# A change to a kernel

A Trainium2 kernel in Tile for eight cores. Each change is traced through the code before it is run; then its result is given, and at the end why.

## The inputs

From the reference program:

~~~python
kernel_name = 'mk_seq_postln_d1_jaxref_r8_39df27'
_drawn_inputs = setup_float32
def setup_float32(seed: int=0):
    np.random.seed(seed)
    _w = jnp.asarray
    def _L0_attn_setup():
        import jax, jax.numpy as jnp
        import numpy as np
        D_MODEL = 128
        NUM_HEADS = 16
        D_K = D_MODEL // NUM_HEADS
        ROPE_THETA = 10000.0
        def _apply_rope(t):
            S, dk = (t.shape[-2], t.shape[-1])
            inv_freq = 1.0 / ROPE_THETA ** (jnp.arange(0, dk, 2) / dk)
            angles = jnp.outer(jnp.arange(S), inv_freq)
            cos = jnp.repeat(jnp.cos(angles), 2, axis=-1).astype(t.dtype)
            sin = jnp.repeat(jnp.sin(angles), 2, axis=-1).astype(t.dtype)
            t_even = t[..., 0::2]
            t_odd = t[..., 1::2]
            t_rot = jnp.stack([-t_odd, t_even], axis=-1).reshape(t.shape)
            return t * cos + t_rot * sin
        key = jax.random.key(0)
        kx, kq, kk, kv, ko = jax.random.split(key, 5)
        B, S = (4, 256)
        std = (2.0 / (D_MODEL + D_MODEL)) ** 0.5
        def w(k):
            return jax.random.truncated_normal(k, -3.0, 3.0, (D_MODEL, D_MODEL), jnp.float32) * std
        return {'x': jax.random.normal(kx, (B, S, D_MODEL), jnp.float32), 'Wq': w(kq), 'Wk': w(kk), 'Wv': w(kv), 'Wo': w(ko)}
    _L0_attn_in = _L0_attn_setup()
    def _L0_ffn_setup():
        import jax, jax.numpy as jnp
        import numpy as np
        B, S, H, E, F = (2, 256, 128, 8, 512)
        key = jax.random.key(0)
        k1, k2, k3, k4 = jax.random.split(key, 4)
        h = jax.random.normal(k1, (B, S, H), dtype=jnp.float32)
        Wr = jax.random.normal(k2, (H, E), dtype=jnp.float32) / np.sqrt(H)
        W1 = jax.random.normal(k3, (E, H, F), dtype=jnp.float32) / np.sqrt(H)
        W2 = jax.random.normal(k4, (E, F, H), dtype=jnp.float32) / np.sqrt(F)
        return {'h': h, 'Wr': Wr, 'W1': W1, 'W2': W2}
    _L0_ffn_in = _L0_ffn_setup()
    _d = {'L0_attn_x': _L0_attn_in['x'], 'L0_attn_Wq': _L0_attn_in['Wq'], 'L0_attn_Wk': _L0_attn_in['Wk'], 'L0_attn_Wv': _L0_attn_in['Wv'], 'L0_attn_Wo': _L0_attn_in['Wo'], 'L0_ffn_Wr': _L0_ffn_in['Wr'], 'L0_ffn_W1': _L0_ffn_in['W1'], 'L0_ffn_W2': _L0_ffn_in['W2']}
    _x0 = _d['L0_attn_x']
    _d['L0_attn_x'] = jax.random.normal(jax.random.fold_in(jax.random.key(0), 1), (4, 1024, 128), dtype=_x0.dtype)
    del _x0
    return _d
def setup_float32(seed=0):
    import zlib
    import numpy as np
    out = dict(_drawn_inputs(seed))
    spreads = {}
    factors = {}
    for name, (base, spread) in spreads.items():
        noise = np.random.default_rng([zlib.crc32(name.encode()), seed]).standard_normal(out[name].shape)
        drawn = base * np.exp(spread * noise) if base else spread * noise
        out[name] = jnp.asarray(drawn.astype(out[name].dtype))
    for name, factor in factors.items():
        out[name] = (out[name] * factor).astype(out[name].dtype)
    return out
def setup_inputs():
    return {k: jnp.asarray(v).astype(jnp.bfloat16) for k, v in setup_float32(0).items()}
~~~

## The kernel

This version passes the check below. Lines that stand in the diff are not repeated here, as marked.

~~~python
import numpy as np
import ml_dtypes
# ... lines 3 to 50 stand in the diff
        tc.sbuf_pool(name="pp", bufs=4) as ppool,
        tc.psum_pool(name="psS", bufs=2) as psS,
        tc.psum_pool(name="psO", bufs=1) as psO,
        tc.psum_pool(name="psH", bufs=2) as psH,
        tc.psum_pool(name="psY", bufs=1) as psY,
# ... lines 56 to 306 stand in the diff
        ) as cc:
            for t in range(4):
                cc.remote_dma_broadcast_einops(
                    every[t][:], ot[t][:], remote_sem=cc.sems[t], repeat="R p f -> S p R f"
                )
# ... lines 312 to 317 stand in the diff
~~~

## The check

Each version is built for the chip and then run in the instruction-level simulator with its race detector on. The run must end, and the outputs must be finite and agree with the reference within bounds. A version can fail by a data race, a semaphore race, a deadlock, NaN or inf, wrong values, a read of memory that it has not written, or a refusal by the build. The simulator fills memory that was never written with NaN and refuses most reads of bytes that still belong to an earlier tile. Tile gives a tile its slot at its first write; tiles of one tag take their slots in the order in which the code first writes them, while other ready work may be reordered; a deadlock over slots is found when the kernel is built.

## Change 1, to the kernel above

~~~diff
--- before.py
+++ after.py
@@ -3,48 +3,50 @@
 from concourse import bass, mybir
 F32 = mybir.dt.float32
 BF = mybir.dt.bfloat16
-U32 = mybir.dt.uint32
+I32 = mybir.dt.int32
 A = mybir.AluOpType
 ACT = mybir.ActivationFunctionType
 X = mybir.AxisListType.X
+ET = mybir.EngineType
 S, D, H, DK, E, F = 1024, 128, 16, 8, 8, 512
 EPS = 1e-5
+SC = float(1.0 / np.sqrt(DK))
+BOUND = 60.0
+BOUND_BITS = int(np.float32(BOUND / SC).view(np.int32))
+NEG = -1e30
 def input_shard_spec():
     return {"L0_attn_x": (("core_a", "core_b"), None, None)}
 def _tables():
+    b = ml_dtypes.bfloat16
     inv = 1.0 / 10000.0 ** (np.arange(0, DK, 2) / DK)
     ang = np.outer(np.arange(S), inv)
-    cos = np.repeat(np.cos(ang), 2, axis=-1)
-    sin = np.repeat(np.sin(ang), 2, axis=-1)
-    cosT = np.tile(cos.T, (H, 1))
-    sinT = np.tile(sin.T, (H, 1))
-    tk = np.stack([cosT, sinT], axis=1)
+    cosT = np.tile(np.repeat(np.cos(ang), 2, axis=-1).T, (H, 1))
+    sinT = np.tile(np.repeat(np.sin(ang), 2, axis=-1).T, (H, 1))
+    rope = np.stack([np.stack([m.reshape(128, 4, 256)[:, t] for m in (cosT, sinT)], 1) for t in range(4)], 0)
     k = np.arange(128)[:, None]
     i = np.arange(64)[None, :]
-    own = np.zeros((2, 128, 2 * 512 + 64))
-    for c in range(2):
-        own[c, :, 0:512] = cosT[:, c::2]
-        own[c, :, 512:1024] = sinT[:, c::2]
-        own[c, :, 1024:1088] = np.where(2 * i + c >= k, 0.0, -1e5)
-    ident = np.eye(128)
-    hm = np.zeros((128, H, 128))
+    negm = np.stack([np.where(2 * i + c >= k, 0.0, NEG) for c in range(2)], 1)
+    q = np.arange(128)[:, None]
+    kk = np.arange(256)[None, :]
+    negq = np.stack([np.where(2 * q + c >= kk, 0.0, NEG) for c in range(2)], 1)
+    hm = np.zeros((128, H))
+    hm2 = np.zeros((128, H))
     for h in range(H):
-        hm[8 * h : 8 * h + 8, h, :] = 1.0
-    b = ml_dtypes.bfloat16
-    return tk.astype(b), own.astype(b), ident.astype(b), hm.astype(b)
+        hm[8 * h : 8 * h + 8, h] = 1.0
+        hm2[64 + h if h < 8 else h - 8, h] = 1.0
+    small = np.concatenate([np.eye(128), hm, negm.reshape(128, 128)], 1)
+    smallf = np.concatenate([np.eye(128), hm2], 1).astype(np.float32)
+    return rope.astype(b), small.astype(b), negq.astype(b), smallf
 def kernel(tc, ins, outs):
     nc = tc.nc
     x = ins["L0_attn_x"][0]
-    tk, own, ident, hm = _tables()
-    d_tk = nc.inline_tensor(tk, name="rope_k")
-    d_own = nc.inline_tensor(own, name="own_tabs")
-    d_id = nc.inline_tensor(ident, name="ident")
-    d_hm = nc.inline_tensor(hm, name="headmask")
-    d_idf = nc.inline_tensor(np.eye(128).astype(np.float32), name="identf")
-    pidp = nc.gpsimd.partition_id()
-    cpool = pidp % 2
-    pide = nc.tensor.partition_id()
-    cpe = pide % 2
+    rope, small, negq, smallf = _tables()
+    d_rope = nc.inline_tensor(rope, name="rope_tab")
+    d_small = nc.inline_tensor(small, name="small_tab")
+    d_negq = nc.inline_tensor(negq, name="negq_tab")
+    d_smallf = nc.inline_tensor(smallf, name="smallf_tab")
+    cpool = nc.gpsimd.partition_id() % 2
+    cpe = nc.tensor.partition_id() % 2
     with (
         tc.sbuf_pool(name="const", bufs=1) as cp,
         tc.sbuf_pool(name="work", bufs=2) as wp,
@@ -56,251 +58,418 @@
     ):
         x_sb = [cp.tile([128, 2, 128], BF, name=f"x_sb{t}") for t in range(4)]
         xv = x.rearrange("(t p c) d -> t p c d", t=4, c=2)
-        idb = cp.tile([128, 128], BF, name="idb")
+        smt = cp.tile([128, 272], BF, name="smt")
+        smf = cp.tile([128, 144], F32, name="smf")
         wq = cp.tile([128, 128], BF, name="wq")
         wk = cp.tile([128, 128], BF, name="wk")
         wv = cp.tile([128, 128], BF, name="wv")
         wo = cp.tile([128, 128], BF, name="wo")
         wr = cp.tile([128, E], BF, name="wr")
         wrf = cp.tile([128, E], F32, name="wrf")
-        idf = cp.tile([128, 128], F32, name="idf")
-        tkt = cp.tile([128, 2, 1024], BF, name="tkt")
-        ownt = cp.tile([128, 1088], BF, name="ownt")
-        hmt = cp.tile([128, H, 128], BF, name="hmt")
-        xo = cp.tile([128, 4, 128], BF, name="xo")
+        tab = [cp.tile([128, 2, 384], BF, name=f"tab{t}") for t in range(4)]
+        ngq = cp.tile([128, 2, 256], BF, name="ngq")
         w1 = cp.tile([128, E, 512], BF, name="w1")
         w2 = cp.tile([128, E, 4, 128], BF, name="w2")
+        idb = smt[:, 0:128]
+        hms = smt[:, 128:144]
+        idf = smf[:, 0:128]
+        hm2 = smf[:, 128:144]
         nc.sync.dma_start(out=x_sb[0][:], in_=xv[0])
         nc.scalar.dma_start(out=wk[:], in_=ins["L0_attn_Wk"][:, :])
-        nc.sync.dma_start(out=idb[:], in_=d_id[:, :])
+        nc.sync.dma_start(out=smt[:], in_=d_small[:, :])
         nc.scalar.dma_start(out=wq[:], in_=ins["L0_attn_Wq"][:, :])
-        nc.sync.dma_start(out=tkt[:], in_=d_tk[:, :, :])
-        nc.gpsimd.dma_start(
-            out=ownt[:], in_=d_own[bass.ds(cpool, 1), :, :].rearrange("o p f -> p (o f)")
-        )
+        nc.sync.dma_start(out=tab[0][:, :, 0:256], in_=d_rope[0])
         nc.sync.dma_start(out=x_sb[1][:], in_=xv[1])
+        nc.scalar.dma_start(out=wv[:], in_=ins["L0_attn_Wv"][:, :])
+        nc.sync.dma_start(out=tab[1][:, :, 0:256], in_=d_rope[1])
         nc.sync.dma_start(out=x_sb[2][:], in_=xv[2])
+        nc.sync.dma_start(out=tab[2][:, :, 0:256], in_=d_rope[2])
         nc.sync.dma_start(out=x_sb[3][:], in_=xv[3])
-        nc.scalar.dma_start(out=wv[:], in_=ins["L0_attn_Wv"][:, :])
-        nc.scalar.dma_start(out=hmt[:], in_=d_hm[:, :, :])
-        nc.gpsimd.dma_start(
-            out=xo[:],
-            in_=x.rearrange("(t p c) d -> p t c d", t=4, c=2)[:, :, bass.ds(cpool, 1), :].rearrange(
-                "p t o d -> p t (o d)"
-            ),
-        )
+        nc.sync.dma_start(out=tab[3][:, :, 0:256], in_=d_rope[3])
+        nc.sync.dma_start(out=ngq[:], in_=d_negq[:, :, :])
+        nc.sync.dma_start(out=smf[:], in_=d_smallf[:, :])
         nc.sync.dma_start(out=wo[:], in_=ins["L0_attn_Wo"][:, :])
         nc.sync.dma_start(out=wr[:], in_=ins["L0_ffn_Wr"][:, :])
-        nc.sync.dma_start(out=idf[:], in_=d_idf[:, :])
         nc.sync.dma_start(out=w1[:], in_=ins["L0_ffn_W1"].rearrange("e h f -> h e f"))
-        nc.sync.dma_start(out=w2[:], in_=ins["L0_ffn_W2"].rearrange("e (a p) h -> p e a h", p=128))
+        nc.sync.dma_start(out=w2[:], in_=ins["L0_ffn_W2"].rearrange("e (p a) h -> p e a h", a=4))
         kA = cp.tile([128, 1024], BF, name="kA")
         kB = cp.tile([128, 1024], BF, name="kB")
-        nc.gpsimd.memset(kA[64:128, :], 1.0)
-        nc.gpsimd.memset(kB[0:64, :], 1.0)
         vaug = cp.tile([128, 8, H, 9], BF, name="vaug")
-        nc.gpsimd.memset(vaug[:, :, :, 8:9], 1.0)
         pz = [cp.tile([128, H, 128], BF, name=f"pz{i}") for i in range(2)]
-        for i in range(2):
-            nc.gpsimd.memset(pz[i][:, :, 0:64], 0.0)
         wqr = cp.tile([128, 128], BF, name="wqr")
         wkr = cp.tile([128, 128], BF, name="wkr")
-        eps_t = cp.tile([128, 1], F32, name="eps_t")
         nhalf = cp.tile([128, 1], F32, name="nhalf")
-        nc.vector.memset(nhalf[:], -0.5)
-        for w, wrot in ((wk, wkr), (wq, wqr)):
-            a = w[:].rearrange("p (i two) -> p i two", two=2)
-            b = wrot[:].rearrange("p (i two) -> p i two", two=2)
-            nc.scalar.activation(b[:, :, 0:1], a[:, :, 1:2], ACT.Copy, scale=-1.0)
-            nc.scalar.activation(b[:, :, 1:2], a[:, :, 0:1], ACT.Copy)
-        nc.vector.tensor_copy(wrf[:], wr[:])
-        idbp = idb
+        e1 = cp.tile([128, 1], F32, name="e1")
+        negm = cp.tile([128, 64], BF, name="negm")
+        hmt = cp.tile([128, H, 128], BF, name="hmt")
+        dum = cp.tile([128, 512], BF, name="dum")
         xT = [cp.tile([128, 256], BF, name=f"xT{t}") for t in range(4)]
         qm = [cp.tile([128, H, 128], BF, name=f"qm{t}") for t in range(4)]
-        def setup(t):
+        am = [cp.tile([128, 3], F32, name=f"am{t}") for t in range(4)]
+        mk = [cp.tile([128, 1], F32, name=f"mk{t}") for t in range(4)]
+        flag = [cp.tile([1, 1], F32, name=f"flag{t}") for t in range(4)]
+        ot = [cp.tile([128, 128], BF, name=f"ot{t}") for t in range(4)]
+        every = [cp.tile([128, 8, 128], BF, name=f"every{t}") for t in range(4)]
+        def kq_step(t):
             pst = psH.tile([128, 2, 128], BF, name="pst", tag="h")
             for c in range(2):
-                nc.tensor.transpose(pst[:, c, :], x_sb[t][:, c, :], idbp[:])
-            nc.scalar.activation(xT[t][:].rearrange("d (n c) -> d c n", c=2), pst[:], ACT.Copy)
-            xn = xT[t][:]
-            psk = psS.tile([128, 1024], F32, name="psk", tag="s")
-            nc.tensor.matmul(psk[:, 0:256], wk[:], xn, start=True, stop=True)
-            nc.tensor.matmul(psk[:, 512:768], wkr[:], xn, start=True, stop=True)
-            t1 = wp.tile([128, 256], BF, name="t1")
-            t2 = wp.tile([128, 256], BF, name="t2")
+                nc.tensor.transpose(pst[:, c, :], x_sb[t][:, c, :], idb)
+            ev = nc.scalar.activation if t == 0 else None
+            if t == 0:
+                nc.scalar.activation(xT[t][:].rearrange("d (n c) -> d c n", c=2), pst[:], ACT.Copy)
+            else:
+                nc.vector.tensor_copy(xT[t][:].rearrange("d (n c) -> d c n", c=2), pst[:])
+        kqt = [None] * 4
+        def proj_step(t):
+            xq = xT[t][:, bass.ds(cpe, 128, step=2)]
+            p1 = psH.tile([128, 512], F32, name="p1", tag="h")
+            nc.tensor.matmul(p1[:, 0:256], wk[:], xT[t][:], start=True, stop=True)
+            nc.tensor.matmul(p1[:, 256:384], wq[:], xq, start=True, stop=True)
+            p2 = psH.tile([128, 512], F32, name="p2", tag="h")
+            nc.tensor.matmul(p2[:, 0:256], wkr[:], xT[t][:], start=True, stop=True)
+            nc.tensor.matmul(p2[:, 256:384], wqr[:], xq, start=True, stop=True)
+            t1 = wp.tile([128, 384], BF, name="t1")
+            t2 = wp.tile([128, 384], BF, name="t2")
+            nc.vector.tensor_tensor(t1[:], p1[:, 0:384], tab[t][:, 0, :], A.mult)
+            nc.vector.tensor_tensor(t2[:], p2[:, 0:384], tab[t][:, 1, :], A.mult)
+            kq = wp.tile([128, 384], BF, name="kq")
+            nc.vector.tensor_tensor(kq[:], t1[:], t2[:], A.add)
+            kqt[t] = kq
+        def amax_step(t):
+            kq = kqt[t]
+            nc.vector.tensor_reduce(
+                am[t][:], kq[:].rearrange("p (a n) -> p a n", a=3), X, A.max, apply_absolute_value=True
+            )
+            bq = wp.tile([128, 1], BF, name="bq")
+            if t == 0:
+                nc.vector.tensor_tensor(mk[t][:], am[t][:, 0:1], am[t][:, 1:2], A.max)
+            else:
+                nc.vector.scalar_tensor_tensor(
+                    mk[t][:], am[t][:, 0:1], am[t][:, 1:2], mk[t - 1][:], A.max, A.max
+                )
+            nc.vector.tensor_tensor(bq[:], mk[t][:], am[t][:, 2:3], A.mult)
+            pf = psH.tile([128, H], F32, name="pf", tag="h")
+            nc.tensor.matmul(pf[:], bq[:].broadcast_to([128, 128]), hms, start=True, stop=True)
+            return pf
+        def flag_step(t, pf):
+            nc.vector.tensor_reduce(flag[t][:], pf[0:1, :], X, A.max)
+        def copy_step(t):
+            kq = kqt[t]
             sl = slice(256 * t, 256 * t + 256)
-            nc.vector.tensor_tensor(t1[:], psk[:, 0:256], tkt[:, 0, sl], A.mult)
-            nc.vector.tensor_tensor(t2[:], psk[:, 512:768], tkt[:, 1, sl], A.mult)
-            nc.vector.tensor_tensor(kA[0:64, sl], t1[0:64, :], t2[0:64, :], A.add)
-            nc.vector.tensor_tensor(kB[64:128, sl], t1[64:128, :], t2[64:128, :], A.add)
-            psq = psS.tile([128, 1024], F32, name="psq", tag="s")
-            xq = xT[t][:, bass.ds(cpe, 128, step=2)]
-            nc.tensor.matmul(psq[:, 0:128], wq[:], xq, start=True, stop=True)
-            nc.tensor.matmul(psq[:, 512:640], wqr[:], xq, start=True, stop=True)
-            q1 = wp.tile([128, 128], BF, name="q1")
-            q2 = wp.tile([128, 128], BF, name="q2")
-            q3 = wp.tile([128, 128], BF, name="q3")
-            nc.vector.tensor_tensor(q1[:], psq[:, 0:128], ownt[:, 128 * t : 128 * t + 128], A.mult)
-            nc.vector.tensor_tensor(
-                q2[:], psq[:, 512:640], ownt[:, 512 + 128 * t : 640 + 128 * t], A.mult
+            if t == 0:
+                nc.scalar.activation(kA[0:64, sl], kq[0:64, 0:256], ACT.Copy)
+                nc.scalar.activation(kB[64:128, sl], kq[64:128, 0:256], ACT.Copy)
+            else:
+                nc.gpsimd.tensor_copy(kA[0:64, sl], kq[0:64, 0:256])
+                nc.gpsimd.tensor_copy(kB[64:128, sl], kq[64:128, 0:256])
+        def mask_step(t, half):
+            hs = slice(8 * half, 8 * half + 8)
+            eng = nc.vector if t <= 1 else nc.gpsimd
+            eng.tensor_tensor(
+                qm[t][:, hs, :], hmt[:, hs, :],
+                kqt[t][:, 256:384].unsqueeze(1).broadcast_to([128, 8, 128]), A.mult,
             )
-            nc.vector.tensor_tensor(q3[:], q1[:], q2[:], A.add)
-            eng = nc.vector if t == 0 else nc.gpsimd
-            eng.tensor_tensor(
-                qm[t][:], hmt[:], q3[:].unsqueeze(1).broadcast_to([128, H, 128]), A.mult
-            )
+        def v_step(t):
             psv = psH.tile([128, 2, H, 8], F32, name="psv", tag="h")
             for j in range(2):
                 nc.tensor.matmul(
                     psv[:, j, :, :].rearrange("p h d -> p (h d)"),
-                    xT[t][:, 128 * j : 128 * j + 128],
-                    wv[:],
-                    start=True,
-                    stop=True,
-                )
-            nc.vector.tensor_copy(vaug[:, 2 * t : 2 * t + 2, :, 0:8], psv[:])
-        negm = ownt[:, 1024:1088]
-        SC = float(1.0 / np.sqrt(DK))
-        def attn(t):
-            po = psO.tile([128, H, 9], F32, name="po", tag="o")
-            first = True
+                    xT[t][:, 128 * j : 128 * j + 128], wv[:], start=True, stop=True,
+                )
+            if t == 0:
+                nc.scalar.activation(vaug[:, 0:2, :, 0:8], psv[:], ACT.Copy)
+            else:
+                nc.vector.tensor_copy(vaug[:, 2 * t : 2 * t + 2, :, 0:8], psv[:])
+        def guard(t):
+            r = nc.values_load(
+                flag[t][0:1, 0:1].bitcast(I32), engines=[ET.PE, ET.DVE],
+                skip_runtime_bounds_check_because="any bit pattern is a valid outcome",
+            )
+            n = 256 * (t + 1)
+            with tc.If(r > BOUND_BITS, preferred_fallthrough_block=False):
+                mc = wp.tile([128, 128], F32, name="mc")
+                nc.vector.memset(mc[:], 0.0)
+                for h in range(H):
+                    kt = kA if h < 8 else kB
+                    ps = psS.tile([128, 1024], F32, name="ps", tag="s")
+                    for b0 in range(0, n, 512):
+                        nn = min(512, n - b0)
+                        last = b0 + nn == n
+                        nc.tensor.matmul(
+                            ps[:, b0 : b0 + nn], qm[t][:, h, :], kt[:, b0 : b0 + nn],
+                            start=True, stop=not last,
+                        )
+                        if last:
+                            nc.tensor.matmul(
+                                ps[:, n - 256 : n], idb, ngq[:, bass.ds(cpe, 1), :], start=False, stop=True
+                            )
+                    col = 64 + h if h < 8 else h - 8
+                    nc.vector.tensor_reduce(mc[:, col : col + 1], ps[:, 0:n], X, A.max)
+                mcb = wp.tile([128, 128], BF, name="mcb")
+                nc.vector.tensor_scalar(mcb[:], mc[:], -1.0, None, A.mult)
+                pm = psH.tile([128, 128], BF, name="pm", tag="h")
+                nc.tensor.transpose(pm[:], mcb[:], idb)
+                for h in range(H):
+                    nc.vector.scalar_tensor_tensor(
+                        qm[t][:, h, :], pm[:], hm2[:, h : h + 1], qm[t][:, h, :], A.mult, A.add
+                    )
+        chunks = []
+        for t in range(4):
             for kb in range(2 * t + 1):
                 for half in range(2):
-                    kt = kA if half == 0 else kB
-                    ps = psS.tile([128, 1024], F32, name="ps", tag="s")
-                    for g in range(2):
-                        h0 = 8 * half + 4 * g
-                        diag = kb == 2 * t
-                        o = ps[:, 512 * g : 512 * g + 512]
+                    chunks.append((t, kb, half))
+            chunks.append((t, 2 * t + 1, 2))
+        po = [None] * 4
+        pstile = {}
+        ptile = {}
+        def scores(ci):
+            t, kb, half = chunks[ci]
+            ps = psS.tile([128, 1024], F32, name="ps", tag="s")
+            ksl = slice(128 * kb, 128 * kb + 128)
+            if half < 2:
+                kt = kA if half == 0 else kB
+                diag = kb == 2 * t
+                for g in range(2):
+                    h0 = 8 * half + 4 * g
+                    o = ps[:, 512 * g : 512 * g + 512]
+                    nc.tensor.matmul(o, kt[:, ksl], qm[t][:, h0 : h0 + 4, :], start=True, stop=not diag)
+                    if diag:
                         nc.tensor.matmul(
-                            o, kt[:, 128 * kb : 128 * kb + 128], qm[t][:, h0 : h0 + 4, :],
-                            start=True, stop=not diag,
+                            o.rearrange("p (h n) -> p h n", h=4)[:, :, 0:64], idb,
+                            negm[:].unsqueeze(1).broadcast_to([128, 4, 64]), start=False, stop=True,
                         )
-                        if diag:
-                            nc.tensor.matmul(
-                                o.rearrange("p (h n) -> p h n", h=4)[:, :, 0:64],
-                                idb[:],
-                                negm.unsqueeze(1).broadcast_to([128, 4, 64]),
-                                start=False, stop=True,
-                            )
-                    p = ppool.tile([128, 8, 128], BF, name="p")
-                    nc.scalar.activation(p[:].rearrange("p h n -> p (h n)"), ps[:], ACT.Exp, scale=SC)
-                    for j in range(8):
-                        h = 8 * half + j
-                        nc.tensor.matmul(
-                            po[:, h, :], p[:, j, :], vaug[:, kb, h, :],
-                            start=first, stop=False, skip_group_check=True,
-                        )
-                        first = False
-            kb = 2 * t + 1
-            ps = psS.tile([128, 1024], F32, name="ps", tag="s")
-            for half in range(2):
-                kt = kA if half == 0 else kB
-                o = ps[:, 512 * half : 512 * half + 512]
+            else:
+                for g in range(2):
+                    kt = kA if g == 0 else kB
+                    o = ps[:, 512 * g : 512 * g + 512]
+                    nc.tensor.matmul(
+                        o, kt[:, ksl], qm[t][:, 8 * g : 8 * g + 8, 64:128], start=True, stop=False
+                    )
+                    nc.tensor.matmul(
+                        o.rearrange("p (h n) -> p h n", h=8), idb,
+                        negm[:].unsqueeze(1).broadcast_to([128, 8, 64]), start=False, stop=True,
+                    )
+            pstile[ci] = ps
+        def expo(ci):
+            t, kb, half = chunks[ci]
+            ps = pstile.pop(ci)
+            if half < 2:
+                p = ppool.tile([128, 8, 128], BF, name="p")
+                nc.scalar.activation(p[:].rearrange("p h n -> p (h n)"), ps[:], ACT.Exp, scale=SC)
+            else:
+                p = pz[t % 2]
+                nc.scalar.activation(
+                    p[:, :, 64:128], ps[:].rearrange("p (h n) -> p h n", h=16), ACT.Exp, scale=SC
+                )
+            ptile[ci] = p
+        def pv(ci):
+            t, kb, half = chunks[ci]
+            if kb == 0 and half == 0:
+                po[t] = psO.tile([128, H, 9], F32, name="po", tag="o")
+            p = ptile.pop(ci)
+            hh = range(8 * half, 8 * half + 8) if half < 2 else range(H)
+            for j, h in enumerate(hh):
                 nc.tensor.matmul(
-                    o, kt[:, 128 * kb : 128 * kb + 128], qm[t][:, 8 * half : 8 * half + 8, 64:128],
-                    start=True, stop=False,
-                )
-                nc.tensor.matmul(
-                    o.rearrange("p (h n) -> p h n", h=8), idb[:],
-                    negm.unsqueeze(1).broadcast_to([128, 8, 64]), start=False, stop=True,
-                )
-            p = pz[t % 2]
-            nc.scalar.activation(
-                p[:, :, 64:128], ps[:].rearrange("p (h n) -> p h n", h=16), ACT.Exp, scale=SC
-            )
-            for h in range(H):
-                nc.tensor.matmul(
-                    po[:, h, :], p[:, h, :], vaug[:, kb, h, :],
-                    start=False, stop=True, skip_group_check=True,
-                )
-            return po
-        def layernorm(src, dst_list, nm):
+                    po[t][:, h, :], p[:, j, :], vaug[:, kb, h, :],
+                    start=(kb == 0 and h == 0), stop=(half == 2), skip_group_check=True,
+                )
+        def ln_stats(src):
             st = wp.tile([128, 6], F32, name="st")
             nc.vector.bn_stats(st[:], src)
             mv = wp.tile([128, 2], F32, name="mv")
             nc.vector.bn_aggr(mv[:], st[:])
             ve = wp.tile([128, 1], F32, name="ve")
-            nc.gpsimd.tensor_scalar(ve[:], mv[:, 1:2], EPS, 1.0, A.add, A.mult)
+            nc.vector.tensor_scalar(ve[:], mv[:, 1:2], EPS, None, A.add)
             rs = wp.tile([128, 1], F32, name="rs")
             nc.gpsimd.tensor_tensor(rs[:], ve[:], nhalf[:], A.pow)
-            for dst in dst_list:
-                nc.vector.tensor_scalar(dst, src, mv[:, 0:1], rs[:], A.subtract, A.mult)
-        ot = [cp.tile([128, 128], BF, name=f"ot{t}") for t in range(4)]
-        def post(t, po):
-            rc = wp.tile([128, H, 1], F32, name="rc")
-            nc.vector.reciprocal(rc[:], po[:, :, 8:9])
-            on = wp.tile([128, H, 8], BF, name="on")
-            nc.vector.tensor_tensor(on[:], po[:, :, 0:8], rc[:].broadcast_to([128, H, 8]), A.mult)
-            pt = psY.tile([128, 128], BF, name="pt", tag="y")
-            nc.tensor.transpose(pt[:], on[:].rearrange("p h d -> p (h d)"), idb[:])
-            onT = wp.tile([128, 128], BF, name="onT")
-            nc.vector.tensor_copy(onT[:], pt[:])
-            py = psY.tile([128, 128], F32, name="py", tag="y")
-            nc.tensor.matmul(py[:], onT[:], wo[:], start=True, stop=False)
-            nc.tensor.matmul(py[:], idb[:], xo[:, t, :], start=False, stop=True)
-            h1 = wp.tile([128, 128], F32, name="h1")
-            layernorm(py[:], [h1[:]], "a")
-            ph = psY.tile([128, 128], F32, name="ph", tag="y")
-            nc.tensor.transpose(ph[:], h1[:], idf[:])
-            h1Tf = wp.tile([128, 128], F32, name="h1Tf")
-            h1T = wp.tile([128, 128], BF, name="h1T")
-            nc.vector.tensor_copy(h1T[:], ph[:])
-            nc.vector.tensor_copy(h1Tf[:], ph[:])
-            pl = psY.tile([128, E], F32, name="pl", tag="y")
-            nc.tensor.matmul(pl[:], h1Tf[:], wrf[:], start=True, stop=True)
-            lg = wp.tile([128, E], F32, name="lg")
-            nc.vector.tensor_copy(lg[:], pl[:])
-            m8 = wp.tile([128, 8], F32, name="m8")
-            nc.vector.max(m8[:], lg[:])
-            G = wp.tile([128, E], F32, name="G")
-            nm = wp.tile([128, 1], F32, name="nm")
-            nc.vector.tensor_scalar(nm[:], m8[:, 0:1], -1.0, None, A.mult)
-            ex = wp.tile([128, E], F32, name="ex")
-            nc.scalar.activation(ex[:], lg[:], ACT.Exp, bias=nm[:])
-            sel = wp.tile([128, E], F32, name="sel")
-            nc.vector.scalar_tensor_tensor(sel[:], lg[:], m8[:, 1:2], ex[:], A.is_ge, A.mult)
-            ss = wp.tile([128, 1], F32, name="ss")
-            nc.vector.tensor_reduce(ss[:], sel[:], X, A.add)
-            rss = wp.tile([128, 1], F32, name="rss")
-            nc.vector.reciprocal(rss[:], ss[:])
-            nc.vector.tensor_scalar(G[:], sel[:], rss[:], None, A.mult)
-            acc = h1
-            for e0 in range(0, E, 4):
-                hids = []
-                for e in range(e0, e0 + 4):
+            return mv, rs
+        def post_steps(t):
+            st = {}
+            def s1():
+                rc = wp.tile([128, H, 1], F32, name="rc")
+                nc.vector.reciprocal(rc[:], po[t][:, :, 8:9])
+                on = wp.tile([128, H, 8], BF, name="on")
+                nc.vector.tensor_tensor(on[:], po[t][:, :, 0:8], rc[:].broadcast_to([128, H, 8]), A.mult)
+                st["on"] = on
+            def s2():
+                pt = psH.tile([128, 128], BF, name="pt", tag="h")
+                nc.tensor.transpose(pt[:], st["on"][:].rearrange("p h d -> p (h d)"), idb)
+                onT = wp.tile([128, 128], BF, name="onT")
+                nc.vector.tensor_copy(onT[:], pt[:])
+                st["onT"] = onT
+            def s3():
+                py = psH.tile([128, 128], F32, name="py", tag="h")
+                nc.tensor.matmul(py[:], st["onT"][:], wo[:], start=True, stop=False)
+                nc.tensor.matmul(py[:], idb, x_sb[t][:, bass.ds(cpe, 1), :], start=False, stop=True)
+                st["mv"], st["rs"] = ln_stats(py[:])
+                st["py"] = py
+            def s4():
+                h1 = wp.tile([128, 128], F32, name="h1")
+                nc.vector.tensor_scalar(h1[:], st["py"][:], st["mv"][:, 0:1], st["rs"][:], A.subtract, A.mult)
+                st["h1"] = h1
+            def s5():
+                ph = psH.tile([128, 128], F32, name="ph", tag="h")
+                nc.tensor.transpose(ph[:], st["h1"][:], idf)
+                h1T = wp.tile([128, 128], BF, name="h1T")
+                nc.vector.tensor_copy(h1T[:], ph[:])
+                h1Tf = wp.tile([128, 128], F32, name="h1Tf")
+                nc.vector.tensor_copy(h1Tf[:], ph[:])
+                st["h1T"], st["h1Tf"] = h1T, h1Tf
+            def s6():
+                pl = psH.tile([128, E], F32, name="pl", tag="h")
+                nc.tensor.matmul(pl[:], st["h1Tf"][:], wrf[:], start=True, stop=True)
+                lg = wp.tile([128, E], F32, name="lg")
+                nc.vector.tensor_copy(lg[:], pl[:])
+                m8 = wp.tile([128, 8], F32, name="m8")
+                nc.vector.max(m8[:], lg[:])
+                d = wp.tile([128, 1], F32, name="d")
+                nc.vector.tensor_tensor(d[:], m8[:, 1:2], m8[:, 0:1], A.subtract)
+                ex = wp.tile([128, 1], F32, name="ex")
+                nc.gpsimd.tensor_tensor(ex[:], e1[:], d[:], A.pow)
+                st.update(lg=lg, m8=m8, ex=ex)
+            def s7():
+                ex, m8, lg = st["ex"], st["m8"], st["lg"]
+                den = wp.tile([128, 1], F32, name="den")
+                nc.vector.tensor_scalar(den[:], ex[:], 1.0, None, A.add)
+                w1_ = wp.tile([128, 1], F32, name="w1_")
+                nc.vector.reciprocal(w1_[:], den[:])
+                w2_ = wp.tile([128, 1], F32, name="w2_")
+                nc.vector.tensor_tensor(w2_[:], ex[:], w1_[:], A.mult)
+                dw = wp.tile([128, 1], F32, name="dw")
+                nc.vector.tensor_tensor(dw[:], w1_[:], w2_[:], A.subtract)
+                ga = wp.tile([128, E], F32, name="ga")
+                nc.vector.tensor_scalar(ga[:], lg[:], m8[:, 1:2], w2_[:], A.is_ge, A.mult)
+                gb = wp.tile([128, E], F32, name="gb")
+                nc.vector.tensor_scalar(gb[:], lg[:], m8[:, 0:1], dw[:], A.is_ge, A.mult)
+                G = wp.tile([128, E], F32, name="G")
+                nc.vector.tensor_tensor(G[:], ga[:], gb[:], A.add)
+                st["G"] = G
+                st["acc"] = st["h1"]
+            hid = {}
+            def f1(e):
+                def go():
                     phd = psH.tile([128, 4, 128], F32, name="phd", tag="h")
+                    w1v = w1[:, e, :].rearrange("h (p a) -> h a p", a=4)
                     for f in range(4):
-                        nc.tensor.matmul(
-                            phd[:, f, :], w1[:, e, 128 * f : 128 * f + 128], h1T[:], start=True, stop=True
+                        nc.tensor.matmul(phd[:, f, :], w1v[:, f, :], st["h1T"][:], start=True, stop=True)
+                    hd = wp.tile([128, 4, 128], BF, name="hd", bufs=4)
+                    if t == 3 and e % 2 == 1:
+                        nc.scalar.activation(hd[:], phd[:], ACT.Relu)
+                    else:
+                        nc.vector.tensor_scalar(hd[:], phd[:], 0.0, None, A.max)
+                    hid[e] = hd
+                return go
+            def f2(e):
+                def go():
+                    if e % 4 == 0:
+                        st["pe"] = psY.tile([128, 4, 128], F32, name="pe", tag="y")
+                    pe = st["pe"]
+                    hd = hid.pop(e)
+                    for f in range(4):
+                        nc.tensor.matmul(pe[:, e % 4, :], hd[:, f, :], w2[:, e, f, :], start=f == 0, stop=f == 3)
+                return go
+            def f3(e4):
+                def go():
+                    for j in range(4):
+                        e = 4 * e4 + j
+                        na = wp.tile([128, 128], F32, name="na")
+                        nc.vector.scalar_tensor_tensor(
+                            na[:], st["pe"][:, j, :], st["G"][:, e : e + 1], st["acc"][:], A.mult, A.add
                         )
-                    hid = wp.tile([128, 4, 128], BF, name=f"hid{e % 4}")
-                    nc.vector.tensor_scalar(hid[:], phd[:], 0.0, None, A.max)
-                    hids.append(hid)
-                pe = psY.tile([128, 4, 128], F32, name="pe", tag="y")
-                for j in range(4):
-                    for f in range(4):
-                        nc.tensor.matmul(
-                            pe[:, j, :], hids[j][:, f, :], w2[:, e0 + j, f, :], start=f == 0, stop=f == 3
-                        )
-                for j in range(4):
-                    na = wp.tile([128, 128], F32, name="na")
-                    nc.vector.scalar_tensor_tensor(
-                        na[:], pe[:, j, :], G[:, e0 + j : e0 + j + 1], acc[:], A.mult, A.add
+                        st["acc"] = na
+                return go
+            def s8():
+                st["mv"], st["rs"] = ln_stats(st["acc"][:])
+            def s9():
+                nc.vector.tensor_scalar(ot[t][:], st["acc"][:], st["mv"][:, 0:1], st["rs"][:], A.subtract, A.mult)
+            pe_ffn = [f1(0), f1(1), f2(0), f1(2), f2(1), f1(3), f2(2), f1(4), f2(3), f3(0), f1(5), f1(6),
+                      f2(4), f2(5), f1(7), f2(6), f2(7), f3(1), s8, s9]
+            return [s1], [s2, s3, s4, s5, s6, s7] + pe_ffn
+        with tc.manual_schedule(engines={ET.PE, ET.Activation, ET.DVE, ET.Pool}):
+            nc.vector.memset(dum[:], 0.0)
+            nc.gpsimd.memset(kA[64:128, :], 1.0)
+            nc.gpsimd.memset(kB[0:64, :], 1.0)
+            pw = psS.tile([128, 1024], F32, name="pw", tag="s")
+            for _ in range(5):
+                nc.tensor.matmul(pw[:, 0:512], dum[:, 0:128], dum[:], start=True, stop=True)
+            for w, wrot in ((wk, wkr), (wq, wqr)):
+                a = w[:].rearrange("p (i two) -> p i two", two=2)
+                b = wrot[:].rearrange("p (i two) -> p i two", two=2)
+                nc.vector.tensor_scalar(b[:, :, 0:1], a[:, :, 1:2], -1.0, None, A.mult)
+                nc.vector.tensor_copy(b[:, :, 1:2], a[:, :, 0:1])
+            nc.vector.memset(nhalf[:], -0.5)
+            nc.vector.memset(e1[:], float(np.e))
+            kq_step(0)
+            nc.scalar.activation(
+                hmt[:], hms.unsqueeze(2).broadcast_to([128, H, 128]), ACT.Copy
+            )
+            for t in range(4):
+                nc.gpsimd.tensor_copy(
+                    tab[t][:, :, 256:384], tab[t][:, :, bass.ds(cpool, 128, step=2)]
+                )
+                if t == 0:
+                    nc.gpsimd.tensor_copy(
+                        negm[:],
+                        smt[:, 144:272].rearrange("p (c n) -> p c n", c=2)[:, bass.ds(cpool, 1), :].rearrange(
+                            "p o n -> p (o n)"
+                        ),
                     )
-                    acc = na
-            layernorm(acc[:], [ot[t][:]], "b")
-        setup(0)
-        pos = [None] * 4
-        pos[0] = attn(0)
-        setup(1)
-        setup(2)
-        setup(3)
-        post(0, pos[0])
-        for t in range(1, 4):
-            pos[t] = attn(t)
-            post(t, pos[t])
-        every = [cp.tile([128, 8, 128], BF, name=f"every{t}") for t in range(4)]
+                    nc.gpsimd.memset(vaug[:, :, :, 8:9], 1.0)
+                    for i in range(2):
+                        nc.gpsimd.memset(pz[i][:, :, 0:64], 0.0)
+            proj_step(0)
+            pf = amax_step(0)
+            copy_step(0)
+            v_step(0)
+            mask_step(0, 0)
+            flag_step(0, pf)
+            mask_step(0, 1)
+            nc.vector.tensor_copy(wrf[:], wr[:])
+            guard(0)
+            pend = {}
+            def setup_fill(t):
+                def am_go():
+                    pend[t] = amax_step(t)
+                return [
+                    lambda: kq_step(t), lambda: proj_step(t), lambda: (copy_step(t), am_go()),
+                    lambda: (mask_step(t, 0), v_step(t)), lambda: (flag_step(t, pend[t]), mask_step(t, 1)),
+                ]
+            fillers = []
+            NCH = len(chunks)
+            first_of = {t: min(i for i, c in enumerate(chunks) if c[0] == t) for t in range(4)}
+            last_of = {t: max(i for i, c in enumerate(chunks) if c[0] == t) for t in range(4)}
+            fillers += setup_fill(1)
+            scores(0)
+            for i in range(NCH):
+                if i + 1 < NCH:
+                    tn = chunks[i + 1][0]
+                    if i + 1 == first_of[tn]:
+                        while fillers and tn == 1:
+                            fillers.pop(0)()
+                        guard(tn)
+                    scores(i + 1)
+                expo(i)
+                if i >= 1:
+                    pv(i - 1)
+                    tp = chunks[i - 1][0]
+                    if i - 1 == last_of[tp]:
+                        a, b = post_steps(tp)
+                        a[0]()
+                        if tp == 0:
+                            fillers = b[:6] + setup_fill(2) + b[6:]
+                        elif tp == 1:
+                            fillers = setup_fill(3) + fillers + b
+                        else:
+                            fillers = fillers + b
+                nf = 2
+                for _ in range(nf):
+                    if fillers:
+                        fillers.pop(0)()
+            pv(NCH - 1)
+            a, b = post_steps(3)
+            a[0]()
+            for f in fillers + b:
+                f()
         ov = outs[0].rearrange("b (t p c) d -> t p b (c d)", t=4, c=2)
         with tc.collective(
             replica_groups=[list(range(8))], shared_outs=[e[:] for e in every], sems=4
@@ -312,6 +481,4 @@
             for t in range(4):
                 cc.wait_inc(cc.sems[t], 16, acquire=[every[t][:]])
         for t in range(4):
-            nc.sync.dma_start(
-                out=ov[t], in_=every[t][:].rearrange("p (b c) d -> p b (c d)", c=2)
-            )
+            nc.sync.dma_start(out=ov[t], in_=every[t][:].rearrange("p (b c) d -> p b (c d)", c=2))
~~~

### Trace

**Step 1. Hunks in order.**
- Header: `I32`, `ET`, `SC`, `BOUND_BITS` and `NEG` are added. `_tables` now returns `rope` [4,128,2,256], `small` [128,272], `negq` [128,2,256] and `smallf` [128,144].
- Constants and loads: `tab`, `ngq`, `smt` and `smf` replace the old tables. The x parity slice `xo` is gone. `w2` is loaded by `(p a)` instead of `(a p)`.
- Setup is split into `kq_step` to `v_step`. `guard` is a runtime If.
- Attention is split into `scores`, `expo` and `pv` over `chunks`. Post is split into fillers.
- All of it runs under `tc.manual_schedule` for PE, Activation, DVE and Pool. The last hunk only reflows one DMA.
- Pools: psS 2, psO 1, psH 2 and psY 1, with tags s, o, h, y.

**Step 2. PSUM space.** `ps` is 1024 × 4 = 4096 bytes, two banks, times 2 bufs = 4. `po` is 16 × 9 × 4 = 576 bytes, one bank. `phd`, `p1` and `pe` need at most one bank each: psH 2, psY 1. That is 4 + 1 + 2 + 1 = 8, exactly the eight banks.

**Step 3. Tables and indices.** Token 256t + 2p + c sits in `x_sb[t][p, c]`, and `xT` puts it in column 2p + c. `xq` takes columns cpe, cpe+2, up to 254 + cpe. The q part of `tab` reads `bass.ds(cpool, 128, step=2)`, at most column 255, inside the 256 that the DMA wrote, and fills 256:384. Both parities come from the same partition id. The residual `x_sb[t][:, bass.ds(cpe, 1), :]` takes the same tokens. `negm` allows 2i + c >= k: right for queries 0–63 on block 2t and for queries 64–127 on block 2t+1. On block 2t+1 the first 64 queries get zeros from `pz`.

**Step 4. FFN permutation.** `w1[:, e, :].rearrange("h (p a) -> h a p", a=4)` makes hidden row p of slice f equal 4p + f. `"e (p a) h -> p e a h"` puts row 4p + a at partition p. The two agree, so the contraction is unchanged.

**Step 5. Does each setup finish before its guard?** The chunk counts are 3, 7, 11, 15, so NCH = 36 and the first indices are 0, 3, 10, 21. Five fillers start: two at i=0, two at i=1; at i=2 the `while` drains the last before `guard(1)`. At i=3 `pv(2)` closes tile 0 and fillers become 6 + 5 + 20 = 31. i=3,4,5 take s2 to s7; i=6 takes kq and proj for 2; i=7 amax and mask/v; i=8 flag and f1(0). `guard(2)` comes at i=9, after the flag. At i=10, `setup_fill(3)` goes in front of the 17 left; i=10,11,12 run it, and `guard(3)` is at i=20. `flag`, `qm`, `kA`, `kB` and `vaug` are all written before their reads.

**Step 6. Slots of tag h.** With fixed program order, a slot deadlock needs a first write placed before the release it needs. `proj_step` uses both slots; it runs after s7 (i=6), after f2(0) (i=10), or after kq_step(t), whose `pst` is already evacuated. `pf` is held from amax to flag while `psv` takes the other slot; `setup_fill` is contiguous, so of the fillers only mask and v lie between. `py` is held from s3 to s4 with nothing else of tag h between. `pm` in the guard finds `pf` already read. No cycle appears.

**Step 7. Tags o, s, y.** `po[1]` is first written by `pv(3)` at i=4, after s1 of tile 0 at i=3. For tile 2 it is i=11 after i=10, and for tile 3 i=22 after i=21. `scores(i+1)` is written while `scores(i)` is live and `scores(i-1)` has been read by `expo(i-1)`: two slots. `pe` is taken at f2(0), read in f3(0), retaken at f2(4), and read in f3(1), which precedes the next tile's f2(0).

**Step 8. Could `ps` inside the guard block on `scores(i)`?** At `guard(2)` score tile 9 is live and its exp comes later. The guard writes sixteen `ps` tiles. Each is reduced by `nc.vector.tensor_reduce(mc[:, col : col + 1], ps[:, 0:n], X, A.max)` before the next. Strict alternation between the two slots would wait on an exp placed after the If. The builder allocates from a free pool; this remains the least certain place.

**Step 9. Work pool.** `on` for tile 2 is written at i=21. The 48 fillers have lost 22 by then, so `on` of tile 1 is still unread; two bufs hold both. `on` of tile 3 comes after the loop, when s2 of tile 1 has run. `hd` has at most three live of four. `na` alternates: each reads its predecessor only. `kq` of tile t is dead before tile t+1's is needed, bar one of two slots.

**Step 10. Guard arithmetic.** Weights have std sqrt(2/256), so q and k are near unit variance. Maxima near 3.5–4 give a sum over eight dims of about 100–120, below 60 × sqrt(8) = 169.7, so the branch is probably skipped. If it is taken, row 64+h of `kA` (ones) meets −max, and `kB` uses row h−8; `hm2` and `col` agree. Masked reads use `ngq` over the last 256 columns, correct for n = 256, 512, 768, 1024. Subtracting a per-query maximum leaves softmax unchanged.

**Step 11. Values without a subtracted maximum.** The bound limits each scaled score to about 60, so exp is finite in fp32 and bf16. A masked score is finite −1e30, and exp gives 0. The identity matmul makes only 0 × −1e30 = −0 terms. Each query sees itself, so the sum is positive.

**Step 12. Accumulation in `po`.** Only `kb == 0 and h == 0` starts. The Trainium skill's PSUM page says such a start clears the bits of the whole bank; the later heads overwrite disjoint columns, then add. `p1` starts two groups in one bank, but the first is complete and only its bits are cleared, not its data. That closes it.

**Step 13. Operand rules.** The Trainium skill gives GpSimd no PSUM access; Pool's compute inputs here are `hmt`, `kq`, `tab`, `smt`, `ve`, `nhalf`, `e1`, `d`, all SBUF, as are the tiles it writes. DVE instructions take one PSUM tensor each: `p1` with `tab`, `po` with `rc`, `pe` with `acc`, `pm` with `qm`. The bf16 PSUM tiles are transposes of bf16 data; `ph` is fp32 with fp32 identity. `pw` is written and never read; `dum` is memset first.

**Step 14. Gates.** `ga` gives w2 to both top experts and `gb` adds w1 − w2 to the first: w1 and w2. `e1` to the power `d` is exp(m2 − m1). This equals the old normalised softmax.

**Step 15. Weighing.** No fault was followed to a failure. The riskiest new access is the guard's `ps` on tag s beside a live score tile. The runtime If's builder rules are the remaining doubt. A pass is expected.

Verdict before the run: it passes the check (chance of passing: 80 in 100).

### Result

The version passed the check.

## Why change 1 passed

A near version deadlocked:

~~~text
concourse.bass_interp.DeadlockException: Deadlock detected!
Tile pf_881 (needed by I-882, InstMatmult from kernel.py::152) is waiting for a slot of tag 'y' of pool 'psY' (bufs=1); all of that tag's slots are held by pe_815.
If the tiles on a line above must be live at the same time, raise bufs= for their tag or give some of them another tag.
Core 0, ins I-885, InstMatmult from kernel.py::175 deadlocked waiting for instruction I-882, InstMatmult from kernel.py::152 to start in instruction I-885
Core 0, ins I-886, InstMatmult from kernel.py::175 deadlocked waiting for instruction I-885, InstMatmult from kernel.py::175 to start in instruction I-886
[cut]
~~~

From that version to this one:

~~~diff
--- before.py
+++ after.py
@@ -149,5 +149,5 @@
                 )
             nc.vector.tensor_tensor(bq[:], mk[t][:], am[t][:, 2:3], A.mult)
-            pf = psY.tile([128, H], F32, name="pf", tag="y")
+            pf = psH.tile([128, H], F32, name="pf", tag="h")
             nc.tensor.matmul(pf[:], bq[:].broadcast_to([128, 128]), hms, start=True, stop=True)
             return pf
~~~

The tightest place is the life of `pe`. It holds the only slot of tag `y` from `f2(0)` to `f3(0)`. When tile 1 ends, at i=10, `fillers = setup_fill(3) + fillers + b` puts a setup between them: `f2(0)` of tile 0 ran at i=9, `kq_step(3)` and `proj_step(3)` run at i=10, `amax_step(3)` at i=11, and `f3(0)` comes after all five setup fillers. `tc.manual_schedule` covers PE and DVE, so the written order stands.

In the near version `pf` was `psY.tile([128, H], F32, name="pf", tag="y")`. The message names `pf_881` waiting for the slot held by `pe_815`. By the code that is tile 3's `pf`: `setup_fill(2)` precedes tile 0's `f2(0)`. The slot frees only after `f3(0)` has read `pe`, and `f3(0)` needs later PE work queued behind the `pf` matmul. I-885 and I-886 are likely the two `v_step` matmuls behind it.

Here `pf = psH.tile([128, H], F32, name="pf", tag="h")` leaves `pe` alone on tag `y`. Both `phd` tiles of `f1(0)` and `f1(1)` are already read into `hd`. While `pf` lives to `flag_step`, `psv` takes the second `h` slot. The rule, that a tile's first write needs a slot whose readers do not depend on work queued behind that write in the fixed order, comes from the code and the message.

On a chip. No chip run of this version is shown, and a pass in the simulator leaves that open.

The trace in hindsight. The forecast was right. Steps 6 and 7 together decided it: `pf` sits in tag `h`, `setup_fill` is contiguous there, and `pe` alone uses tag `y` from `f2(0)` to `f3(0)`. Neither step says that `setup_fill(3)` falls inside the life of `pe`, which is where the near version deadlocked. The recount agrees: NCH = 36, 31 fillers at i=3, 17 left plus 5 and 26 making 48 at i=10, guards at i=9 and i=20. Step 10's range of 100–120, and so its view that the branch is skipped, is a guess about the inputs; no run shown says which arm ran. The pass settles step 8's build doubt about `ps` slots inside the guard.

To carry over. When filler work is spliced into a fixed engine order, list every tile live at the splice point, and check that no spliced tile shares a one-slot tag with a tile whose last reader comes after the splice.
